# A change to a kernel

A Trainium2 kernel in Tile. Each change is traced through the code before it is run; then its result is given, and at the end why.

## The inputs

From the reference program:

~~~python
kernel_name = 'mk_adj_resnorm_d1_adj_256_054488'
def setup_inputs(seed: int = 0):
    np.random.seed(seed)
    _w = jnp.asarray
    def _rec_inputs():
        import jax
        import jax.numpy as jnp
        _gk = jax.random.key(seed)
        x = -7.109e-05 + 0.9999 * jax.random.normal(jax.random.fold_in(_gk, 1), (8, 2048, 256), jnp.float32)
        _a = jax.random.bernoulli(jax.random.fold_in(_gk, 2), 0.00390625, (2048, 2048))
        _a = jnp.logical_or(_a, jnp.swapaxes(_a, -1, -2))
        _a = jnp.logical_or(_a, jnp.eye(2048, dtype=bool))
        adj = _a.astype(jnp.int32)
        return x, adj
    x, adj = _rec_inputs()
    def _L0_gnn_setup():
        import jax, jax.numpy as jnp
        import numpy as np
        EPS = 1e-05
        def _layernorm(x, g, b):
            mu = jnp.mean(x, axis=-1, keepdims=True)
            var = jnp.mean(jnp.square(x - mu), axis=-1, keepdims=True)
            return (x - mu) * jax.lax.rsqrt(var + EPS) * g + b
        key = jax.random.key(seed)
        ks = jax.random.split(key, 8)
        F, N, C, H = (4096, 64, 256, 8)
        x = jax.random.normal(ks[0], (F, N, C), dtype=jnp.float32)
        adj = jax.random.randint(ks[1], (N, N), 0, 2, dtype=jnp.int32)
        adj = jnp.maximum(adj, jnp.eye(N, dtype=jnp.int32))
        s = 1.0 / np.sqrt(C)
        w_qkv = jax.random.normal(ks[2], (C, 3 * C), dtype=jnp.float32) * s
        w1 = jax.random.normal(ks[3], (C, C), dtype=jnp.float32) * s
        b1 = jnp.zeros((C,), dtype=jnp.float32)
        w2 = jax.random.normal(ks[4], (C, C), dtype=jnp.float32) * s
        b2 = jnp.zeros((C,), dtype=jnp.float32)
        ln1_g = jnp.ones((C,), jnp.float32)
        ln1_b = jnp.zeros((C,), jnp.float32)
        ln2_g = jnp.ones((C,), jnp.float32)
        ln2_b = jnp.zeros((C,), jnp.float32)
        return {'x': x, 'adj': adj, 'w_qkv': w_qkv, 'ln1_g': ln1_g, 'ln1_b': ln1_b, 'ln2_g': ln2_g, 'ln2_b': ln2_b, 'w1': w1, 'b1': b1, 'w2': w2, 'b2': b2}
    _L0_gnn_all = _L0_gnn_setup()
    _L0_gnn_in = {k: v for k, v in _L0_gnn_all.items() if k in ('w_qkv', 'ln1_g', 'ln1_b', 'ln2_g', 'ln2_b', 'w1', 'b1', 'w2', 'b2', )}
    del _L0_gnn_all
    return {
        "x": x,
        "adj": adj,
        "L0_gnn_w_qkv": _L0_gnn_in["w_qkv"],
        "L0_gnn_ln1_g": _L0_gnn_in["ln1_g"],
        "L0_gnn_ln1_b": _L0_gnn_in["ln1_b"],
        "L0_gnn_ln2_g": _L0_gnn_in["ln2_g"],
        "L0_gnn_ln2_b": _L0_gnn_in["ln2_b"],
        "L0_gnn_w1": _L0_gnn_in["w1"],
        "L0_gnn_b1": _L0_gnn_in["b1"],
        "L0_gnn_w2": _L0_gnn_in["w2"],
        "L0_gnn_b2": _L0_gnn_in["b2"],
    }
~~~

## The kernel

This version passes the check below.

~~~python
import math
from collections import deque
from contextlib import ExitStack
import concourse.bass as bass
import concourse.tile as tile
from concourse import mybir
from concourse._compat import with_exitstack
from concourse.masks import make_identity
F32 = mybir.dt.float32
BF16 = mybir.dt.bfloat16
I32 = mybir.dt.int32
F8 = mybir.dt.float8e5
AF = mybir.ActivationFunctionType
ALU = mybir.AluOpType
AX = mybir.AxisListType
P = 128
H = 8
D = 32
CH = 512
EPS = 1e-5
SUM_MIN = 1e-25
SUM_MAX = 1e19
BANK, TURNED, ROOM, INPUTS = -1, -2, -3, -10
MASKED = -57344.0
BIG = 2.0 ** 64
LOWEST = -3.0e38
def stats(nc, small, t, mhalf):
    st = small.tile([P, nc.vector.BN_STATS_DIM], F32, name="st")
    nc.vector.bn_stats(st, t)
    mv = small.tile([P, nc.vector.BN_AGGR_DIM], F32, name="mv")
    nc.vector.bn_aggr(mv, st)
    rs = small.tile([P, 1], F32, name="rs")
    nc.gpsimd.tensor_scalar(rs, mv[:, 1:2], EPS, 1.0, op0=ALU.add, op1=ALU.mult)
    nc.gpsimd.tensor_tensor(rs, rs, mhalf, ALU.pow)
    return mv, rs
def normalize(nc, dst, t, mv, rs):
    nc.vector.tensor_scalar(dst, t, mv[:, 0:1], rs, op0=ALU.subtract, op1=ALU.mult)
@with_exitstack
def fast_path(ctx, tc, cst, x, adj, out, RS):
    nc = tc.nc
    F, N, C = x.shape
    NCK, TPC, MB = N // CH, CH // P, N // P
    LD = 3
    dp = ctx.enter_context(tc.tile_pool(name="dp", bufs=1, space=bass.MemoryType.DRAM))
    mkp = ctx.enter_context(tc.tile_pool(name="mkp", bufs=2))
    ld = ctx.enter_context(tc.tile_pool(name="ld", bufs=LD))
    kp = ctx.enter_context(tc.tile_pool(name="kp", bufs=2 * NCK + 2))
    qp = ctx.enter_context(tc.tile_pool(name="qp", bufs=2 * NCK + 2))
    vp = ctx.enter_context(tc.tile_pool(name="vp", bufs=2 * NCK + 2))
    pp = ctx.enter_context(tc.tile_pool(name="pp", bufs=10))
    work = ctx.enter_context(tc.tile_pool(name="work", bufs=1))
    yp = ctx.enter_context(tc.tile_pool(name="yp", bufs=2))
    op = ctx.enter_context(tc.tile_pool(name="op", bufs=1))
    small = ctx.enter_context(tc.tile_pool(name="small", bufs=4))
    ps_s = [ctx.enter_context(tc.tile_pool(name=f"ps_s{i}", bufs=1, space=bass.MemoryType.PSUM)) for i in range(3)]
    ps_x = [ctx.enter_context(tc.tile_pool(name=f"ps_x{i}", bufs=1, space=bass.MemoryType.PSUM)) for i in range(2)]
    ctx.enter_context(tc.manual_schedule())
    ident, identb, wqkv, w1s, w2s = cst["ident"], cst["identb"], cst["wqkv"], cst["w1s"], cst["w2s"]
    state = {"pair": 0, "side": None, "turn": 0, "turned": False, "tails": 0}
    def score_pair():
        i = state["pair"]
        state["pair"] = (i + 1) % 3
        return ps_s[i].tile([P, 2, CH], F32, name=f"s{i}")
    def bank(dt=F32):
        shape = [P, CH] if dt == F32 else [P, 2, CH]
        if state["side"] is not None:
            i = 1 - state["side"]
            return ps_x[i].tile(shape, dt, name=f"x{i}")
        i = state["turn"]
        state["turn"] = (i + 1) % 5
        pool = ps_s[i] if i < 3 else ps_x[i - 3]
        return pool.tile(shape, dt, name=f"s{i}" if i < 3 else f"x{i - 3}")
    live = [None] * LD
    def take(shape, dt):
        live.pop(0)
        live.append(ld.tile(shape, dt, name="in"))
        return live[-1]
    def give(t):
        live[:] = [None if u is t else u for u in live]
    MD = dp.tile([NCK, P, MB * CH // 4], I32, name="md")
    MK = {}
    def words(mask):
        return mask.rearrange("p b q -> p (b q)").bitcast(I32)
    def turn_mask(qc, mc):
        if mc == 0:
            MK[0, qc] = mkp.tile([P, MB, CH], F8, name="mask")
        yield INPUTS - 3
        cv = take([P, TPC, CH], BF16)
        ts = [take([P, 2, CH], I32) for _ in range(2)]
        for half, t in enumerate(ts):
            q0 = qc * CH + half * 2 * P
            nc.sync.dma_start(t, adj[q0:q0 + 2 * P, mc * CH:(mc + 1) * CH].rearrange("(j p) m -> p j m", p=P))
            nc.vector.tensor_scalar(cv[:, 2 * half:2 * half + 2, :], t, 0.0, MASKED, op0=ALU.is_le, op1=ALU.mult)
            give(t)
            yield 1
        yield 1
        yield from mask_blocks(qc, mc, cv)
        give(cv)
    def mask_blocks(qc, mc, cv):
        for half in range(2):
            yield BANK
            ps = bank(BF16)
            for r in range(2):
                for j in range(TPC):
                    rr = 2 * half + r
                    nc.tensor.transpose(ps[:, r, j * P:(j + 1) * P], cv[:, j, rr * P:(rr + 1) * P], identb)
            nc.vector.tensor_tensor(MK[0, qc][:, mc * TPC + 2 * half:mc * TPC + 2 * half + 2, :], ps,
                                    cst["ones"][:, 0:1, None].to_broadcast([P, 2, CH]), ALU.min, saturate=False)
        if mc == NCK - 1:
            nc.sync.dma_start(MD[qc], words(MK[0, qc]))
    def load_mask(f, qc):
        MK[f, qc] = mkp.tile([P, MB, CH], F8, name="mask")
        nc.sync.dma_start(words(MK[f, qc]), MD[qc])
    QT, KT, V, XT = {}, {}, {}, {}
    XD = [dp.tile([NCK, P, 2, CH], F32, name=f"xd{f}") for f in range(F)]
    def queries(f, c, xT):
        for g in range(2):
            yield BANK
            QT[f, c, g] = channels(qp, "qT", xT, g * P)
    def turn_rows(xc, xT):
        for a in range(2):
            yield BANK
            ps = bank()
            for j in range(TPC):
                nc.tensor.transpose(ps[:, j * P:(j + 1) * P], xc[:, j, a * P:(a + 1) * P], ident)
            nc.scalar.copy(xT[:, a, :], ps)
    def turn(f, c):
        yield INPUTS - 2
        xc, xT = take([P, TPC, C], F32), take([P, 2, CH], F32)
        nc.sync.dma_start(xc, x[f, c * CH:(c + 1) * CH, :].rearrange("(j p) c -> p j c", p=P))
        yield 3
        yield from turn_rows(xc, xT)
        give(xc)
        nc.sync.dma_start(XD[f][c], xT)
        XT[f, c] = xT
        yield 1
        yield from queries(f, c, xT)
        give(xT)
    def channels(pool, name, xT, k0):
        ps = bank()
        for a in range(2):
            nc.tensor.matmul(ps, wqkv[:, a, k0:k0 + P], xT[:, a, :], start=(a == 0), stop=(a == 1))
        t = pool.tile([P, CH], F32, name=name)
        nc.scalar.copy(t, ps)
        return t
    def reload(f, c):
        while (f, c) not in XT:
            yield 1
        yield INPUTS - 1
        xT = take([P, 2, CH], F32)
        nc.sync.dma_start(xT, XD[f][c])
        yield 3
        return xT
    def project(f, c, g, xT=None):
        if xT is None:
            xT = yield from reload(f, c)
            while len(KT) < (2 * f + g) * NCK + c:
                yield 1
        yield BANK
        KT[f, c, g] = channels(kp, "kT", xT, C + g * P)
        yield BANK
        ps = bank()
        for j in range(TPC):
            for a in range(2):
                nc.tensor.matmul(ps[:, j * P:(j + 1) * P], xT[:, a, j * P:(j + 1) * P],
                                 wqkv[:, a, 2 * C + g * P:2 * C + (g + 1) * P], start=(a == 0), stop=(a == 1))
        v = vp.tile([P, TPC, P], F32, name="v")
        nc.scalar.copy(v, ps.rearrange("p (j c) -> p j c", c=P))
        V[f, c, g] = v
        give(xT)
    PT, O, OT, RC = {}, {}, {}, {}
    def scores(item):
        f, qc, g, mb = item
        pt = PT[item] = pp.tile([P, 4, CH], F32, name="p")
        ps2 = [score_pair() for _ in range(2)]
        for half in (1, 0):
            for j in range(2):
                r = D * (2 * half + j)
                nc.tensor.matmul(ps2[half][:, j, :], KT[f, mb // TPC, g][r:r + D, (mb % TPC) * P:(mb % TPC + 1) * P],
                                 QT[f, qc, g][r:r + D, :], start=True, stop=True)
        for half, ps in enumerate(ps2):
            nc.vector.tensor_tensor(pt[:, 2 * half:2 * half + 2, :], ps,
                                    MK[f, qc][:, mb, None, :].to_broadcast([P, 2, CH]), ALU.add)
        nc.scalar.activation(pt, pt, AF.Exp, scale=1.0 / math.sqrt(D))
    LAST = MB - 1
    def values(item):
        f, qc, g, mb = item
        grp = (f, qc, g)
        if mb == 0:
            i = state["side"]
            O[grp] = ps_x[i].tile([P, CH], F32, name=f"x{i}")
        for h in range(4):
            r = D * h
            nc.tensor.matmul(O[grp][r:r + D, :], V[f, mb // TPC, g][:, mb % TPC, r:r + D], PT[item][:, h, :],
                             start=(mb == 0), stop=(mb == LAST))
        if mb == LAST:
            OT[grp] = op.tile([P, CH], F32, name=f"oT{g}")
            nc.scalar.copy(OT[grp], O.pop(grp))
    POOLED = (0, 3, 6, 8, 11, 13, 15)
    MOVED = ((1, 4, 7, 10), (2, 5, 9, 12))
    ALONE = 14
    SUM = 4
    def add_up(item):
        f, qc, g, mb = item
        for chain in MOVED:
            if mb in chain[1:]:
                nc.gpsimd.dma_start(PT[f, qc, g, chain[0]], PT.pop(item), accum_op=ALU.add)
        if mb in POOLED[1:]:
            first = PT[f, qc, g, POOLED[0]]
            nc.gpsimd.tensor_tensor(first, first, PT.pop(item), ALU.add)
    def norm(t):
        mv = small.tile([P, TPC, nc.vector.BN_AGGR_DIM], F32, name="mv")
        for j in range(TPC):
            st = small.tile([P, nc.vector.BN_STATS_DIM], F32, name="st")
            nc.vector.bn_stats(st, t[:, j, :])
            nc.vector.bn_aggr(mv[:, j, :], st)
            yield 1
        rs = small.tile([P, TPC], F32, name="rs")
        nc.gpsimd.tensor_scalar(rs, mv[:, :, 1], EPS, 1.0, op0=ALU.add, op1=ALU.mult)
        nc.gpsimd.tensor_tensor(rs, rs, cst["mhalf"], ALU.pow)
        nb = small.tile([P, TPC], F32, name="nb")
        nc.gpsimd.tensor_tensor(nb, mv[:, :, 0], rs, ALU.mult)
        nc.gpsimd.tensor_scalar(nb, nb, -1.0, 1.0, op0=ALU.mult, op1=ALU.mult)
        yield 2
        for j in range(TPC):
            nc.scalar.activation(t[:, j, :], t[:, j, :], AF.Identity, bias=nb[:, j:j + 1], scale=rs[:, j:j + 1])
            yield 1
    def rows(v):
        return v[:, None, :].to_broadcast([P, TPC, C])
    def denominator(f, qc, g):
        grp = (f, qc, g)
        terms = [PT.pop((f, qc, g, ALONE))] + [PT.pop((f, qc, g, chain[0])) for chain in MOVED + (POOLED,)]
        yield BANK
        ps = bank()
        for n, term in enumerate(terms):
            if n == 2:
                yield BANK
            for h in range(4):
                r = D * h
                nc.tensor.matmul(ps[r:r + D, :], cst["ones"], term[:, h, :], start=(n == 0), stop=(n == 3))
        dT = op.tile([P, CH], F32, name="dT")
        nc.scalar.copy(dT, ps)
        yield 1
        yield BANK
        ps = bank()
        for j in range(TPC):
            nc.tensor.transpose(ps[:, j * P:(j + 1) * P], dT[:, j::TPC], ident)
        if g == 0:
            RC[f, qc] = op.tile([P, TPC, H], F32, name="rc")
        rc = RC[f, qc]
        den = ps.rearrange("p (j c) -> p j c", c=P)[:, :, ::D]
        nc.vector.reciprocal(rc[:, :, 4 * g:4 * g + 4], den)
        nc.vector.tensor_tensor(RS[:, 0], RS[:, 0], den, ALU.add)
        nc.vector.tensor_tensor(RS[:, 1], RS[:, 1], den, ALU.min)
        if g == 1:
            begin = items.index((f, qc, g, LAST)) + SUM + 2
            start(begin, outcome(f, qc), begin)
    def outcome(f, qc):
        yield ROOM
        state["tails"] += 1
        rc = RC.pop((f, qc))
        xin = x[f, qc * CH:(qc + 1) * CH, :].rearrange("(p j) c -> p j c", p=P)
        y = yp.tile([P, TPC, C], F32, name="y")
        for gg in range(2):
            oT = OT.pop((f, qc, gg))
            yield BANK
            ps = bank()
            for j in range(TPC):
                nc.tensor.transpose(ps[:, j * P:(j + 1) * P], oT[:, j::TPC], ident)
            nc.vector.tensor_tensor(y[:, :, gg * P:(gg + 1) * P].rearrange("p j (h d) -> p j h d", d=D),
                                    ps.rearrange("p (j h d) -> p j h d", h=4, d=D),
                                    rc[:, :, 4 * gg:4 * gg + 4, None].to_broadcast([P, TPC, 4, D]), ALU.mult)
        nc.gpsimd.dma_start(y, xin, accum_op=ALU.add)
        begin = items.index((f, qc, 1, LAST)) + SUM + 2
        start(begin + 10, tail(f, qc, y, xin), begin + 26)
    def tail(f, qc, y, xin):
        yield from norm(y)
        yield TURNED
        state["turned"] = True
        yT = work.tile([P, 2, CH], F32, name="turned")
        for a in range(2):
            yield BANK
            ps = bank()
            for j in range(TPC):
                nc.tensor.transpose(ps[:, j * P:(j + 1) * P], y[:, j, a * P:(a + 1) * P], ident)
            nc.scalar.activation(yT[:, a, :], ps, AF.Identity, bias=cst["be1c"][:, a:a + 1], scale=cst["g1c"][:, a:a + 1])
        yield 1
        nc.gpsimd.tensor_tensor(y, y, rows(cst["g1r"]), ALU.mult)
        yield 1
        nc.gpsimd.tensor_tensor(y, y, rows(cst["be1b2r"]), ALU.add)
        hT = work.tile([P, 2, CH], F32, name="hT")
        for d in range(2):
            yield BANK
            ps = bank()
            for a in range(2):
                nc.tensor.matmul(ps, w1s[:, a, d * P:(d + 1) * P], yT[:, a, :], start=(a == 0), stop=(a == 1))
            nc.scalar.activation(hT[:, d, :], ps, AF.Relu, bias=cst["b1s"][:, d:d + 1], scale=1.0)
        state["turned"] = False
        yield 1
        z = y
        for jj in range(0, TPC, 2):
            yield BANK
            ps = bank()
            for j in range(jj, jj + 2):
                for d in range(2):
                    nc.tensor.matmul(ps[:, (j - jj) * C:(j - jj + 1) * C], hT[:, d, j * P:(j + 1) * P], w2s[:, d, :],
                                     start=(d == 0), stop=(d == 1))
            nc.vector.tensor_tensor(z[:, jj:jj + 2, :], ps.rearrange("p (b c) -> p b c", c=C), z[:, jj:jj + 2, :], ALU.add)
        yield 1
        yield from norm(z)
        nc.gpsimd.tensor_tensor(z, z, rows(cst["g2r"]), ALU.mult)
        yield 1
        nc.gpsimd.tensor_tensor(z, z, rows(cst["be2r"]), ALU.add)
        yield 1
        nc.gpsimd.dma_start(z, xin, accum_op=ALU.add)
        yield 7
        yield from norm(z)
        nc.sync.dma_start(out[f, qc * CH:(qc + 1) * CH, :].rearrange("(p j) c -> p j c", p=P), z)
        state["tails"] -= 1
    fill = []
    def start(t, gen, due):
        fill.append([t, gen, 1, due])
        fill.sort(key=lambda e: e[3])
    def advance(t, banks):
        inputs = True
        for e in list(fill):
            while e[0] <= t:
                if e[2] == BANK:
                    if not banks:
                        break
                    banks -= 1
                elif e[2] < INPUTS:
                    inputs = inputs and not any(u is not None for u in live[:INPUTS - e[2]])
                    if not inputs:
                        break
                elif e[2] == TURNED and state["turned"] or e[2] == ROOM and state["tails"] == 2:
                    break
                e[2] = next(e[1], None)
                if e[2] is None:
                    fill.remove(e)
                    break
                if e[2] > 0:
                    e[0] = t + e[2]
    def mask_ahead(qc):
        for mc in range(NCK):
            yield from turn_mask(qc, mc)
    items = [(f, qc, g, mb) for f in range(F) for qc in range(NCK) for g in range(2) for mb in range(MB)]
    LEAD = 2
    NEXT = {(1, 1): [(turn, 0)], (3, 1): [(turn, 1)], (3, 10): [(project, 0, 0)], (5, 1): [(turn, 2)],
            (5, 8): [(project, 1, 0)], (6, 0): [(turn, 3)], (6, 4): [(project, 2, 0)], (6, 8): [(project, 3, 0)],
            (6, 12): [(project, 0, 1)], (7, 0): [(project, 1, 1)], (7, 4): [(project, 2, 1)], (7, 8): [(project, 3, 1)]}
    def begin():
        flat = [pp.tile([P, 4, CH], F32, name="p").rearrange("p a q -> p (a q)") for _ in range(NCK + NCK // 2)]
        cols = [t.bitcast(I32).rearrange("p (j m) -> p j m", m=CH) for t in flat[:NCK]]
        cv = [t[:, i * 2 * CH:(i + 1) * 2 * CH].bitcast(BF16).rearrange("p (j m) -> p j m", m=CH)
              for t in flat[NCK:] for i in range(2)]
        rows = [pp.tile([P, 4, CH], F32, name="p") for _ in range(NCK)]
        for c in range(NCK):
            xc = rows[c][:, 0:2, :].rearrange("p a (b c) -> p (a b) c", c=C)
            nc.sync.dma_start(xc, x[0, c * CH:(c + 1) * CH, :].rearrange("(j p) c -> p j c", p=P))
            nc.sync.dma_start(cols[c], adj[0:CH, c * CH:(c + 1) * CH].rearrange("(j p) m -> p j m", p=P))
        MK[0, 0] = mkp.tile([P, MB, CH], F8, name="mask")
        for c in range(NCK):
            nc.vector.tensor_scalar(cv[c], cols[c], 0.0, MASKED, op0=ALU.is_le, op1=ALU.mult)
            xT = rows[c][:, 2:4, :]
            yield from turn_rows(rows[c][:, 0:2, :].rearrange("p a (b c) -> p (a b) c", c=C), xT)
            nc.sync.dma_start(XD[0][c], xT)
            XT[0, c] = xT
            if c == 0:
                yield from queries(0, 0, xT)
            yield from project(0, c, 0, xT)
            yield from mask_blocks(0, c, cv[c])
        for k in range(LEAD):
            scores(items[k])
        for c in range(NCK):
            yield from project(0, c, 1, rows[c][:, 2:4, :])
    def ask(f, c):
        xT = yield from reload(f, c)
        yield from queries(f, c, xT)
        give(xT)
    for _ in begin():
        pass
    for c in range(1, NCK):
        start(0, ask(0, c), 2 * MB * c - LEAD - 1)
    state["side"] = 0
    for t, (f, qc, g, mb) in enumerate(items):
        if mb == 0 and t:
            state["side"] = 1 - state["side"]
        if f == 0 and g == 0 and mb == 0 and qc + 1 < NCK:
            start(t, mask_ahead(qc + 1), t + 28)
        if g == 1 and mb == 0 and (f or qc == NCK - 1) and (f + 1 < F or qc + 1 < NCK):
            load_mask(f + (qc + 1) // NCK, (qc + 1) % NCK)
        if f + 1 < F:
            for what, *which in NEXT.get((2 * qc + g, mb), []):
                due = t + MB // 2 if what is turn else items.index((f + 1, 0, which[1], which[0] * TPC)) - LEAD - 1
                start(t, what(f + 1, *which), due)
        if mb:
            advance(t, 1)
        if t + LEAD < len(items):
            nf, _, ng, nmb = items[t + LEAD]
            t0 = t
            while (nf, nmb // TPC, ng) not in V:
                advance(t0, 1)
                t0 += 1
            scores(items[t + LEAD])
        values(items[t])
        add_up(items[t])
        if mb == LAST:
            start(t + SUM, denominator(f, qc, g), t)
    t = len(items)
    while fill:
        t += 1
        advance(t, 1)
@with_exitstack
def general_path(ctx, tc, cst, x, adj, out):
    nc = tc.nc
    F, N, C = x.shape
    NT, NCK, TPC = N // P, N // CH, CH // P
    keep = ctx.enter_context(tc.tile_pool(name="gkeep", bufs=1))
    wk = ctx.enter_context(tc.tile_pool(name="gwork", bufs=1))
    small = ctx.enter_context(tc.tile_pool(name="gsmall", bufs=2))
    psp = ctx.enter_context(tc.tile_pool(name="gps", bufs=2, space=bass.MemoryType.PSUM))
    ident = cst["ident"]
    wqkv, w1s, w2s = cst["wqkv"], cst["w1s"], cst["w2s"]
    qsel = keep.tile([P, 2], F32, name="qsel")
    for i in range(4):
        for par in range(2):
            nc.gpsimd.memset(qsel[i * D:(i + 1) * D, par:par + 1], 1.0 / math.sqrt(D) / BIG if i % 2 == par else 0.0)
    KT = keep.tile([P, 2, N], F32, name="gk")
    QT = keep.tile([P, 2, N], F32, name="gq")
    V = keep.tile([P, NT, C], F32, name="gv")
    with tc.For_i(0, F, 1) as f:
        for c in range(NCK):
            xc = wk.tile([P, TPC, C], F32, name="gx")
            nc.sync.dma_start(xc, x[bass.ds(f, 1), c * CH:(c + 1) * CH, :].rearrange("o (j p) c -> p (o j) c", p=P))
            xT = wk.tile([P, 2, CH], F32, name="gxT")
            ps = psp.tile([P, 2, CH], F32, name="g")
            for a in range(2):
                for j in range(TPC):
                    nc.tensor.transpose(ps[:, a, j * P:(j + 1) * P], xc[:, j, a * P:(a + 1) * P], ident)
            nc.scalar.copy(xT, ps)
            for dst, k0 in ((KT, C), (QT, 0)):
                ps = psp.tile([P, 2, CH], F32, name="g")
                for g in range(2):
                    for a in range(2):
                        nc.tensor.matmul(ps[:, g, :], wqkv[:, a, k0 + g * P:k0 + (g + 1) * P], xT[:, a, :],
                                         start=(a == 0), stop=(a == 1))
                nc.scalar.copy(dst[:, :, c * CH:(c + 1) * CH], ps)
            ps = psp.tile([P, 2, CH], F32, name="g")
            psv = ps.rearrange("p a (b c) -> p (a b) c", c=C)
            for j in range(TPC):
                for a in range(2):
                    nc.tensor.matmul(psv[:, j, :], xT[:, a, j * P:(j + 1) * P], wqkv[:, a, 2 * C:],
                                     start=(a == 0), stop=(a == 1))
            nc.scalar.copy(V[:, c * TPC:(c + 1) * TPC, :], psv)
        with tc.For_i(0, N, P) as n0:
            xs = wk.tile([P, C], F32, name="gxs")
            nc.sync.dma_start(xs, x[bass.ds(f, 1), bass.ds(n0, P), :].rearrange("o p c -> p (o c)"))
            ai = wk.tile([P, N], I32, name="gai")
            nc.sync.dma_start(ai, adj[bass.ds(n0, P), :])
            adjs = wk.tile([P, N], F32, name="gadj")
            nc.vector.tensor_scalar(adjs, ai, 0.0, -1.0, op0=ALU.is_le, op1=ALU.mult)
            q = wk.tile([P, 2, P], F32, name="gqn")
            nc.vector.tensor_copy(q, QT[:, :, bass.ds(n0, P)])
            qz = wk.tile([P, 2, 2, P], F32, name="gqz")
            for par in range(2):
                nc.vector.tensor_scalar(qz[:, :, par, :], q, qsel[:, par:par + 1], None, op0=ALU.mult)
            y = wk.tile([P, C], F32, name="gy")
            for h in range(H):
                g, i = divmod(h, 4)
                j, par = divmod(i, 2)
                sm = wk.tile([P, N], F32, name="gsm")
                mx = small.tile([P, NCK], F32, name="gmx")
                for mc in range(NCK):
                    ps = psp.tile([P, CH], F32, name="g")
                    nc.tensor.matmul(ps, qz[64 * j:64 * j + 64, g, par, :],
                                     KT[64 * j:64 * j + 64, g, mc * CH:(mc + 1) * CH], start=True, stop=True)
                    nc.vector.tensor_tensor_reduce(
                        out=sm[:, mc * CH:(mc + 1) * CH], in0=ps, in1=adjs[:, mc * CH:(mc + 1) * CH], scale=BIG,
                        scalar=LOWEST, op0=ALU.add, op1=ALU.max, accum_out=mx[:, mc:mc + 1])
                nb = small.tile([P, 1], F32, name="gnb")
                nc.vector.tensor_reduce(nb, mx, AX.X, ALU.max, negate=True)
                sums = small.tile([P, 1], F32, name="gsum")
                nc.scalar.activation(sm, sm, AF.Exp, bias=nb, scale=1.0, accum_out=sums)
                rsum = small.tile([P, 1], F32, name="grs")
                nc.vector.reciprocal(rsum, sums)
                o = psp.tile([P, D], F32, name="go")
                for mc in range(NCK):
                    pt = psp.tile([P, TPC, P], F32, name="g")
                    for r in range(TPC):
                        nc.tensor.transpose(pt[:, r, :], sm[:, mc * CH + r * P:mc * CH + (r + 1) * P], ident)
                    pts = wk.tile([P, TPC, P], F32, name="gpt")
                    nc.scalar.copy(pts, pt)
                    for r in range(TPC):
                        m = mc * TPC + r
                        nc.tensor.matmul(o, pts[:, r, :], V[:, m, h * D:(h + 1) * D], start=(m == 0), stop=(m == NT - 1))
                nc.vector.tensor_scalar(y[:, h * D:(h + 1) * D], o, rsum, None, op0=ALU.mult)
            nc.vector.tensor_tensor(y, y, xs, ALU.add)
            mv, rs = stats(nc, small, y, cst["mhalf"][:, 0:1])
            normalize(nc, y, y, mv, rs)
            nc.vector.tensor_tensor(y, y, cst["g1r"], ALU.mult)
            nc.vector.tensor_tensor(y, y, cst["be1r"], ALU.add)
            py = psp.tile([P, 2, P], F32, name="g")
            for a in range(2):
                nc.tensor.transpose(py[:, a, :], y[:, a * P:(a + 1) * P], ident)
            yT = wk.tile([P, 2, P], F32, name="gyT")
            nc.scalar.copy(yT, py)
            ph = psp.tile([P, 2, P], F32, name="g")
            for d in range(2):
                for a in range(2):
                    nc.tensor.matmul(ph[:, d, :], w1s[:, a, d * P:(d + 1) * P], yT[:, a, :], start=(a == 0), stop=(a == 1))
            hT = wk.tile([P, 2, P], F32, name="ghT")
            for d in range(2):
                nc.scalar.activation(hT[:, d, :], ph[:, d, :], AF.Relu, bias=cst["b1s"][:, d:d + 1], scale=1.0)
            pf = psp.tile([P, C], F32, name="g")
            for d in range(2):
                nc.tensor.matmul(pf, hT[:, d, :], w2s[:, d, :], start=(d == 0), stop=(d == 1))
            z = wk.tile([P, C], F32, name="gz")
            nc.vector.tensor_tensor(z, pf, y, ALU.add)
            nc.vector.tensor_tensor(z, z, cst["b2r"], ALU.add)
            mv, rs = stats(nc, small, z, cst["mhalf"][:, 0:1])
            normalize(nc, z, z, mv, rs)
            nc.vector.tensor_tensor(z, z, cst["g2r"], ALU.mult)
            nc.vector.tensor_tensor(z, z, cst["be2r"], ALU.add)
            nc.vector.tensor_tensor(z, z, xs, ALU.add)
            mv, rs = stats(nc, small, z, cst["mhalf"][:, 0:1])
            normalize(nc, z, z, mv, rs)
            nc.sync.dma_start(out[bass.ds(f, 1), bass.ds(n0, P), :].rearrange("o p c -> p (o c)"), z)
@with_exitstack
def kernel_body(
    ctx: ExitStack,
    tc: tile.TileContext,
    x: bass.AP,
    adj: bass.AP,
    w_qkv: bass.AP,
    ln1_g: bass.AP,
    ln1_b: bass.AP,
    ln2_g: bass.AP,
    ln2_b: bass.AP,
    w1: bass.AP,
    b1: bass.AP,
    w2: bass.AP,
    b2: bass.AP,
    out: bass.AP,
):
    nc = tc.nc
    F, N, C = x.shape
    assert C == H * D == 2 * P and N % CH == 0
    NCK, TPC = N // CH, CH // P
    const = ctx.enter_context(tc.tile_pool(name="const", bufs=1))
    cst = {}
    def weight(name, src):
        t = cst[name] = const.tile([P, 2, src.shape[1]], F32, name=name)
        nc.scalar.dma_start(t, src.rearrange("(a p) k -> p a k", p=P))
    def row_of(pool, name, v):
        t = cst[name] = pool.tile([P, C], F32, name=name)
        nc.gpsimd.dma_start(t, bass.AP(tensor=v.tensor, offset=v.offset, ap=[[0, P], [1, C]]))
    def cols_of(name, v):
        t = cst[name] = const.tile([P, 2], F32, name=name)
        nc.gpsimd.dma_start(t, v.rearrange("(a p) -> p a", p=P))
    weight("wqkv", w_qkv)
    weight("w1s", w1)
    weight("w2s", w2)
    cols_of("b1s", b1)
    cols_of("g1c", ln1_g)
    cols_of("be1c", ln1_b)
    for name, v in (("g1r", ln1_g), ("g2r", ln2_g), ("be2r", ln2_b), ("be1b2r", ln1_b)):
        row_of(const, name, v)
    with tc.tile_pool(name="tmp", bufs=1) as tmp:
        row_of(tmp, "b2r", b2)
        nc.gpsimd.tensor_tensor(cst["be1b2r"], cst["be1b2r"], cst.pop("b2r"), ALU.add)
    cst["ident"] = const.tile([P, P], F32, name="ident")
    make_identity(nc, cst["ident"])
    cst["identb"] = const.tile([P, P], BF16, name="identb")
    nc.vector.tensor_copy(cst["identb"], cst["ident"])
    cst["ones"] = const.tile([P, D], F32, name="ones")
    nc.gpsimd.memset(cst["ones"], 1.0)
    cst["mhalf"] = const.tile([P, TPC], F32, name="mhalf")
    nc.gpsimd.memset(cst["mhalf"], -0.5)
    RS = const.tile([P, 2, TPC, H // 2], F32, name="RS")
    nc.gpsimd.memset(RS[:, 0], 0.0)
    nc.gpsimd.memset(RS[:, 1], 1.0)
    fast_path(tc, cst, x, adj, out, RS)
    with tc.tile_pool(name="gd", bufs=1) as gd, \
            tc.tile_pool(name="gdp", bufs=1, space=bass.MemoryType.PSUM) as gdp:
        ok = gd.tile([P, 2], F32, name="ok")
        nc.vector.tensor_reduce(ok[:, 0:1], RS[:, 0].rearrange("p a b -> p (a b)"), AX.X, ALU.add)
        nc.vector.tensor_reduce(ok[:, 1:2], RS[:, 1].rearrange("p a b -> p (a b)"), AX.X, ALU.min)
        nc.vector.tensor_scalar(ok[:, 0:1], ok[:, 0:1], SUM_MAX, None, op0=ALU.is_le)
        nc.vector.tensor_scalar(ok[:, 1:2], ok[:, 1:2], SUM_MIN, None, op0=ALU.is_ge)
        ps = gdp.tile([2, 1], F32, name="okp")
        nc.tensor.matmul(ps, ok, cst["ones"][:, 0:1], start=True, stop=True)
        n_ok = gd.tile([2, 1], F32, name="nok")
        nc.vector.tensor_copy(n_ok, ps)
        ps1 = gdp.tile([1, 1], F32, name="okq")
        nc.tensor.matmul(ps1, n_ok, cst["ones"][0:2, 0:1], start=True, stop=True)
        bad = gd.tile([1, 1], I32, name="bad")
        nc.vector.tensor_scalar(bad, ps1, 2.0 * P, None, op0=ALU.is_lt)
        flag = nc.values_load(bad[0:1, 0:1], min_val=0, max_val=1)
    with tc.If(flag > 0):
        with tc.tile_pool(name="grow", bufs=1) as grow:
            row_of(grow, "be1r", ln1_b)
            row_of(grow, "b2r", b2)
            general_path(tc, cst, x, adj, out)
_PRE = "L0_gnn_"
_INS = ["x", "adj"] + [_PRE + n for n in ("w_qkv", "ln1_g", "ln1_b", "ln2_g", "ln2_b", "w1", "b1", "w2", "b2")]
_OUTS = [((8, 2048, 256), "float32")]
def kernel(**inputs):
    import numpy as _np
    import concourse.bacc as _bacc
    import concourse.tile as _tile
    from concourse import mybir as _mybir
    from concourse.bass_utils import run_bass_kernel_spmd as _run
    nc = _bacc.Bacc("TRN2", target_bir_lowering=False, num_devices=1)
    arrays, args = {}, []
    for name in _INS:
        a = _np.ascontiguousarray(inputs[name])
        arrays[f"in_{name}_dram"] = a
        args.append(nc.dram_tensor(f"in_{name}_dram", a.shape, _mybir.dt.from_np(a.dtype), kind="ExternalInput").ap())
    for i, (shape, dtype) in enumerate(_OUTS):
        dt = _mybir.dt.from_np(_np.dtype(dtype))
        args.append(nc.dram_tensor(f"out_{i}_dram", shape, dt, kind="ExternalOutput").ap())
    with _tile.TileContext(nc) as tc:
        kernel_body(tc, *args)
    r = _run(nc, [arrays], core_ids=[0])
    return r.results[0]["out_0_dram"]
~~~

## The check

Each version is built for the chip and then run in the instruction-level simulator with its race detector on. The run must end, and the outputs must be finite and agree with the reference within bounds. A version can fail by a data race, a semaphore race, a deadlock, NaN or inf, wrong values, a read of memory that it has not written, or a refusal by the build. The simulator fills memory that was never written with NaN and refuses most reads of bytes that still belong to an earlier tile. Tile gives a tile its slot at its first write; tiles of one tag take their slots in the order in which the code first writes them, while other ready work may be reordered; a deadlock over slots is found when the kernel is built.

## Change 1, to the kernel above

~~~diff
--- before.py
+++ after.py
@@ -42,12 +42,12 @@
     NCK, TPC, MB = N // CH, CH // P, N // P
     LD = 3
     dp = ctx.enter_context(tc.tile_pool(name="dp", bufs=1, space=bass.MemoryType.DRAM))
-    mkp = ctx.enter_context(tc.tile_pool(name="mkp", bufs=2))
+    mkp = ctx.enter_context(tc.tile_pool(name="mkp", bufs=MB // 2 + 1))
     ld = ctx.enter_context(tc.tile_pool(name="ld", bufs=LD))
     kp = ctx.enter_context(tc.tile_pool(name="kp", bufs=2 * NCK + 2))
     qp = ctx.enter_context(tc.tile_pool(name="qp", bufs=2 * NCK + 2))
     vp = ctx.enter_context(tc.tile_pool(name="vp", bufs=2 * NCK + 2))
-    pp = ctx.enter_context(tc.tile_pool(name="pp", bufs=10))
+    pp = ctx.enter_context(tc.tile_pool(name="pp", bufs=11))
     work = ctx.enter_context(tc.tile_pool(name="work", bufs=1))
     yp = ctx.enter_context(tc.tile_pool(name="yp", bufs=2))
     op = ctx.enter_context(tc.tile_pool(name="op", bufs=1))
@@ -77,13 +77,15 @@
         return live[-1]
     def give(t):
         live[:] = [None if u is t else u for u in live]
-    MD = dp.tile([NCK, P, MB * CH // 4], I32, name="md")
+    MD = dp.tile([NCK, MB // 2, P, 2 * CH // 4], I32, name="md")
     MK = {}
+    made, coming = set(), deque()
     def words(mask):
         return mask.rearrange("p b q -> p (b q)").bitcast(I32)
+    def mask_piece(t, qc, k):
+        MK[t, qc, k] = mkp.tile([P, 2, CH], F8, name="mask")
+        return MK[t, qc, k]
     def turn_mask(qc, mc):
-        if mc == 0:
-            MK[0, qc] = mkp.tile([P, MB, CH], F8, name="mask")
         yield INPUTS - 3
         cv = take([P, TPC, CH], BF16)
         ts = [take([P, 2, CH], I32) for _ in range(2)]
@@ -91,12 +93,14 @@
             q0 = qc * CH + half * 2 * P
             nc.sync.dma_start(t, adj[q0:q0 + 2 * P, mc * CH:(mc + 1) * CH].rearrange("(j p) m -> p j m", p=P))
             nc.vector.tensor_scalar(cv[:, 2 * half:2 * half + 2, :], t, 0.0, MASKED, op0=ALU.is_le, op1=ALU.mult)
+            yield 1
+        yield 1
+        yield from mask_blocks(qc, mc, cv, [t.rearrange("p j m -> p (j m)").bitcast(F8)[:, 0:2 * CH].rearrange("p (b q) -> p b q", q=CH)
+                                            for t in ts])
+        for t in ts:
             give(t)
-            yield 1
-        yield 1
-        yield from mask_blocks(qc, mc, cv)
         give(cv)
-    def mask_blocks(qc, mc, cv):
+    def mask_blocks(qc, mc, cv, to=None):
         for half in range(2):
             yield BANK
             ps = bank(BF16)
@@ -104,13 +108,13 @@
                 for j in range(TPC):
                     rr = 2 * half + r
                     nc.tensor.transpose(ps[:, r, j * P:(j + 1) * P], cv[:, j, rr * P:(rr + 1) * P], identb)
-            nc.vector.tensor_tensor(MK[0, qc][:, mc * TPC + 2 * half:mc * TPC + 2 * half + 2, :], ps,
-                                    cst["ones"][:, 0:1, None].to_broadcast([P, 2, CH]), ALU.min, saturate=False)
-        if mc == NCK - 1:
-            nc.sync.dma_start(MD[qc], words(MK[0, qc]))
-    def load_mask(f, qc):
-        MK[f, qc] = mkp.tile([P, MB, CH], F8, name="mask")
-        nc.sync.dma_start(words(MK[f, qc]), MD[qc])
+            k = 2 * mc + half
+            m = to[half] if to else mask_piece(0, qc, k)
+            nc.vector.tensor_tensor(m, ps, cst["ones"][:, 0:1, None].to_broadcast([P, 2, CH]), ALU.min, saturate=False)
+            nc.sync.dma_start(MD[qc, k], words(m))
+            made.add((qc, k))
+    def load_mask(f, qc, k):
+        nc.sync.dma_start(words(mask_piece(f, qc, k)), MD[qc, k])
     QT, KT, V, XT = {}, {}, {}, {}
     XD = [dp.tile([NCK, P, 2, CH], F32, name=f"xd{f}") for f in range(F)]
     def queries(f, c, xT):
@@ -180,7 +184,7 @@
                                  QT[f, qc, g][r:r + D, :], start=True, stop=True)
         for half, ps in enumerate(ps2):
             nc.vector.tensor_tensor(pt[:, 2 * half:2 * half + 2, :], ps,
-                                    MK[f, qc][:, mb, None, :].to_broadcast([P, 2, CH]), ALU.add)
+                                    MK[f, qc, mb // 2][:, mb % 2, None, :].to_broadcast([P, 2, CH]), ALU.add)
         nc.scalar.activation(pt, pt, AF.Exp, scale=1.0 / math.sqrt(D))
     LAST = MB - 1
     def values(item):
@@ -359,7 +363,6 @@
             xc = rows[c][:, 0:2, :].rearrange("p a (b c) -> p (a b) c", c=C)
             nc.sync.dma_start(xc, x[0, c * CH:(c + 1) * CH, :].rearrange("(j p) c -> p j c", p=P))
             nc.sync.dma_start(cols[c], adj[0:CH, c * CH:(c + 1) * CH].rearrange("(j p) m -> p j m", p=P))
-        MK[0, 0] = mkp.tile([P, MB, CH], F8, name="mask")
         for c in range(NCK):
             nc.vector.tensor_scalar(cv[c], cols[c], 0.0, MASKED, op0=ALU.is_le, op1=ALU.mult)
             xT = rows[c][:, 2:4, :]
@@ -382,14 +385,15 @@
         pass
     for c in range(1, NCK):
         start(0, ask(0, c), 2 * MB * c - LEAD - 1)
+        start(0, mask_ahead(c), 2 * MB * c - MB // 2)
     state["side"] = 0
     for t, (f, qc, g, mb) in enumerate(items):
         if mb == 0 and t:
             state["side"] = 1 - state["side"]
-        if f == 0 and g == 0 and mb == 0 and qc + 1 < NCK:
-            start(t, mask_ahead(qc + 1), t + 28)
-        if g == 1 and mb == 0 and (f or qc == NCK - 1) and (f + 1 < F or qc + 1 < NCK):
-            load_mask(f + (qc + 1) // NCK, (qc + 1) % NCK)
+        if g == 1 and mb % 2 and (f + 1 < F or qc + 1 < NCK):
+            coming.append((f + (qc + 1) // NCK, (qc + 1) % NCK, mb // 2))
+        while coming and coming[0][1:] in made:
+            load_mask(*coming.popleft())
         if f + 1 < F:
             for what, *which in NEXT.get((2 * qc + g, mb), []):
                 due = t + MB // 2 if what is turn else items.index((f + 1, 0, which[1], which[0] * TPC)) - LEAD - 1
~~~

### Trace

1. Hunks in order (NCK=4, TPC=4, MB=16, LD=3).
- `mkp` bufs 2→9; `pp` bufs 10→11: SBUF totals.
- `MD` becomes [4,8,128,256] I32 in DRAM; `mask_piece` allocates [P,2,CH] F8 under tag "mask".
- `turn_mask`: both `ts` ("in" slots of `ld`) are kept to the end and reused as F8 targets `to`.
- `mask_blocks`: writes one piece per half, stores it to `MD[qc,k]`, records `made`; `load_mask` loads one piece.
- `scores` reads `MK[f,qc,mb//2][:, mb%2]`.
- `begin` drops the whole-mask tile.
- Main loop: three `mask_ahead` start at t=0; loads go through `coming`.

2. Does SBUF still fit? Mask: 2×8192 = 16384 B becomes 9×1024 = 9216 B (−7168). `pp` gains 4×512×4 = 8192 B. Net +1024 B per partition. New total in bytes:
- pp 90112; kp, qp, vp 3×10×2048 = 61440; ld 12288; mkp 9216; work 8192; yp 8192.
- op: oT0, oT1, dT 6144, plus rc 128 = 6272.
- small: mv 32, st 24 padded to 32, rs 32, nb 32, times 4 = 512.
- Fast path sum: 196224.
- const: wqkv 6144, w1s and w2s 4096, three column tiles 96, four rows 4096, ident 512, identb 256, ones 128, mhalf 32, RS 128 = 15488.
- Total 211712 B. The Trainium skill's "SBUF — State Buffer" gives about 208 KiB usable after the descriptor scratch, 212992 B. Margin about 1,200 B. With 128 B padding on the small tiles the total grows by about 1.9 KiB and would exceed it; the allocator's padding code is not printed. At 32 B padding it fits.

3. Shapes and indices. `words(m)` on [P,2,512] F8 gives 1024 B = 256 I32, equal to `2 * CH // 4`. For `to`: I32 [P,1024] bitcast F8 is [P,4096]; `[:, 0:2*CH]` gives [P,2,512], contiguous, bitcast back to 256 words. k = 2·mc+half holds key blocks 4·mc+2·half+r = 2k+r. `scores` reads piece mb//2, row mb%2: mb=0→(0,0), mb=7→(3,1), mb=15→(7,1). The mapping equals the old `mc*TPC+2*half+r`.

4. Does the F8 write destroy adjacency still needed? Both `tensor_scalar(cv[...], t, ...)` calls are emitted before `mask_blocks`. The first VectorE write into `ts[0]` follows the read of `ts[0]` and the transposes of `cv`. It is a WAR on one tile, tracked by Tile. The store reads only the 1024 bytes just written. The instruction is the previous one (PSUM bf16 input, SBUF `ones`, F8 out) with another SBUF destination at a tile start, so it is aligned.

5. Slot bookkeeping of `ld`. `yield INPUTS - 3` needs `live[:3]` all None. After three takes, live = [cv, ts0, ts1] until the end. Any other taker fails its `live[:n]` test, since `live[0]` is cv, so nothing allocates meanwhile. Progress needs only time and BANK grants, one per `advance`. After `give`, a new "in" tile waits for the store to `MD`, which waits on a VectorE op emitted earlier: no cycle. First writes run ts0, ts1 DMA and cv in the unchanged order.

6. `begin`: `mask_blocks(0,c,cv[c])` with `to=None` allocates pieces (0,0,0..7), 8 of 9 slots, and stores `MD[0,k]`. The scores of items 0, 1 follow all eight writes. `pp` use in `begin` is 10 of 11.

7. Mask slot rotation. For a chunk starting at T, g=1 covers t = T+16+mb. At odd mb, piece k=(mb−1)/2 of the next chunk is queued. Allocation number 8+k needs the slot of allocation k−1, the current piece k−1, read last by scores of (g=1, mb'=2k−1) = mb−2. Those scores are emitted at step T+16+mb−4, before the load. First trip: t=17, k=0 takes the free ninth slot. t=19, k=1 reuses piece 0, last read by item 17, emitted at t=15. Last: t=31, k=7 reuses piece 6, read by item 29, emitted at t=27. In steady state k=0 reuses piece 7 of the chunk before the current one, long finished. The load on the sync queue waits on work emitted earlier: VectorE adds and the stores to `MD`. A delayed load only widens these gaps.

8. Is each piece allocated before `scores` looks it up? Piece k of the next chunk is first read by item T+32+2k, emitted at step T+30+2k, after the `while coming` loop of that step. For f≥1 `made` is full and the load comes at T+17+2k, 13 steps ahead. For f=0 it depends on `made`; a late piece gives a KeyError at build.
- Dues sort as: mask_ahead(1) 24, ask1 29, mask_ahead(2) 56, ask2 61, mask_ahead(3) 88, ask3 93; `denominator` has due t and goes first.
- mc=0 of mask_ahead(1): t=1 take and half 0; t=2 half 1; t=3 `yield 1`; t=4 BANK granted, piece 0; t=5 BANK, piece 1, gives, and next take in the same pass. About 4 steps per mc.
- Pieces (1,0),(1,1) at t=4,5; (1,2),(1,3) at 8,9; (1,4),(1,5) at 12,13; mc=3 takes at 13, banks at t=17 (t=16 has no `advance`) and 18. All eight are made by about t=18, against deadlines 30..44.

9. Does holding `ld` starve `ask(0,1)`? At t=18 the slots free; ask1 takes in that pass and sleeps to 21. mask_ahead(2) needs all three slots, so it blocks. The denominator of (0,0,0) takes banks at t=19, 20, 22. ask1's two banks fall around t=21 and 23, so QT[0,1,*] exists before step 30.
- mask_ahead(2) then runs about 16 steps plus skipped mb=0 steps and banks lost to denominator, outcome and tail: from 23 to roughly 45–50. `turn(1,0)` starts at t=17 with due 25; it sorts ahead of ask1 but behind mask_ahead(1), so it takes at t=18. Correcting the above: turn takes two slots at 18, ask1 the third; both finish by about t=27, still before 30. mask_ahead(2) starts near 27, ends near 50; deadlines are 62+2k.
- `turn(1,1)` (t=49, due 57) and ask2 (due 61) follow, done near 58–60, before step 62. mask_ahead(3) runs from about 60, yielding between chunks to project(1,0,0) and turn(1,2), ending near 88, against 94+2k. ask3 must get its first bank by 94: margin is small but present, since `ask` takes one slot and two banks.

10. DRAM order. `load_mask` is emitted only once `made` holds (qc,k), which is added right after the store is emitted. Both go through the pool tile `MD`, so Tile draws the RAW edge; the queue order is not relied on. The removed whole-mask store and load carried only those edges. At f=0, qc=3 the loads read `MD[0,k]`, stored in `begin`.

11. Weighing. No fault is certain. Possible ones are both build refusals: the SBUF total within about 1,200 B of the limit, and a late ask3 or mask piece in the trace schedule. The riskiest new access is the mask slot reuse by `load_mask`, closed by `bufs=MB // 2 + 1` with the `mb % 2` timing. The forecast is a pass.

Verdict before the run: it passes the check (chance of passing: 70 in 100).

### Result

The version deadlocked.

~~~text
DeadlockException: Deadlock detected!
Tile in_3090 (needed by I-3091, InstDMACopy from kernel.py::155) is waiting for a slot of tag 'in' (without tag= or offset=, a tile's tag is its name) of pool 'ld' (bufs=3); all of that tag's slots are held by in_2617, in_2667, in_3052.
Tile x1_2814 (needed by I-2815, InstMatmult from kernel.py::300) is waiting for a slot of tag 'x1' (without tag= or offset=, a tile's tag is its name) of pool 'ps_x1' (bufs=1); all of that tag's slots are held by x1_2788.
If the tiles on a line above must be live at the same time, raise bufs= for their tag or give some of them another tag.
  line 627, in kernel: with _tile.TileContext(nc) as tc:
~~~

## Trying a fix

The PE queue stops at `x1_2814`, for the `w1s` matmul in `tail`; `x1_2788` holds the only `x1` slot. `denominator` alone keeps a bank over `yield BANK`, at `n == 2`. Recounted, `denominator(0, 2, 1)` has due 95, as has `tail` of (0, 1), which was started earlier and sorts first. The earlier mask work pushes ask3 to t=94 and 95, so that tail transposes at 97 and 98 and sleeps at 99. `denominator` takes its bank at 99; at 100 the tail takes the next, before the denominator's last matmuls and copy, which the bank's release needs. `in_3090` is likely held up behind PE. A repair must give every started `denominator` its second grant next. Its due in `start` covers all competitors; splitting the accumulation would need another tile.

~~~diff
--- before.py
+++ after.py
@@ -411,5 +411,5 @@
         add_up(items[t])
         if mb == LAST:
-            start(t + SUM, denominator(f, qc, g), t)
+            start(t + SUM, denominator(f, qc, g), -1)
     t = len(items)
     while fill:
~~~

Every other due is positive, so `denominator` heads `fill` and takes its two grants in successive advances, with nothing between. New risk: delayed tails. Recounted, `tail` of (0, 0) ends at 101 and `outcome(0, 2)` transposes `oT0` near 104, before its rewrite at 111; ask3 keeps 94 and 95. `outcome(0, 3)` follows near 138, before 143. The SBUF total stays about 1 KiB above the old one and could still be refused. A pass is likelier. Chance of passing: 82 in 100.

The patched version passed the check.

The run confirms that the denominator's priority was the fault, and that SBUF fits; the patched version was not run on a chip. The patch cures the fault and keeps the whole change, but other work gives way to each started `denominator`. "A repair must give every started `denominator` its second grant next" is too strong: dropping the `yield BANK` under `if n == 2:` would also close the gap, which no run tested.

## Why change 1 failed

The rule comes from the code and the message: a one-slot tag cannot be reallocated before its holder's last use, and `tc.manual_schedule()` keeps the emitted order.

Before the change, `mask_ahead(qc + 1)` started only at t=32·qc. The `ask` calls took their slots early, so the tail likely got its `w1s` banks before the tied denominator opened its own. Timing alone protected these lines.

On a chip. The build stops while the instructions are being ordered, so no program exists and nothing reaches a chip.

The trace in hindsight. Step 8 states "`denominator` has due t and goes first". That was assumed without comparing it with `start(begin + 10, tail(...), begin + 26)`, which can give an equal due and then wins the stable sort.

No step visited the `yield BANK` inside `denominator`'s accumulation. Steps 8 and 9 treated bank grants only as deadlines for dictionary lookups, never as ownership of a one-slot tag. Stepping `advance` on to t=100 shows the interleave.

Step 9 has further errors:
- The first denominator's banks fall at 19, 20, 21, not "19, 20, 22".
- `mask_ahead(2)` loses no bank to `tail`: the only tail then started has due 63, which sorts after 56.
- `mask_ahead(3)` does not yield "to project(1,0,0) and turn(1,2)"; its due of 88 precedes 125 and 89.
- `ask(0,3)` has no margin: its first bank, at 94, comes in the very step whose `scores` call reads `QT[0,3,0]`.

Step 5 lists the first writes as "ts0, ts1 DMA and cv"; the code writes ts0, then cv, then ts1, which has no part in the fault. The risks named in step 11 did not occur. The SBUF sum recounts to 211712 B, and the patched version has the same pools.

To carry over. When a change moves start times or priorities in a hand-written emission scheduler, find every generator that holds a one-slot tile across a yield. Step the schedule, ties included, to see whether another taker of that tag can be emitted inside the gap.
